# A change to a kernel

A Trainium2 kernel in raw Bass. Each change is traced through the code before it is run; then its result is given, and at the end why.

## The reference

~~~python
import numpy as np
import jax
import jax.numpy as jnp
def _softmax(x, axis=-1):
    return jax.nn.softmax(x, axis=axis)
def _gelu(x):
    return jax.nn.gelu(x, approximate=True)
def _silu(x):
    return jax.nn.silu(x)
def _sigmoid(x):
    return jax.nn.sigmoid(x)
def _layernorm(x, axis=-1, eps=1e-05):
    m = jnp.mean(x, axis=axis, keepdims=True)
    v = jnp.var(x, axis=axis, keepdims=True)
    return (x - m) / jnp.sqrt(v + eps)
def _scatter_add(tgt, idx, src, axis=0):
    return tgt.at[idx].add(src)
def _segment_sum(src, seg, n):
    return jax.ops.segment_sum(src, seg, n)
kernel_name = 'mk_adj_resnorm_d2_adj_r2_647bff'
def setup_inputs(seed: int=0):
    np.random.seed(seed)
    _w = jnp.asarray
    def _rec_inputs():
        import jax
        import jax.numpy as jnp
        _gk = jax.random.key(seed)
        x = -0.0002928 + 1 * jax.random.normal(jax.random.fold_in(_gk, 1), (2048, 512), jnp.float32)
        _w = (1.0 + jnp.arange(2048, dtype=jnp.float32)) ** (-0.5)
        _w = _w / _w.mean()
        _pij = jnp.clip(0.0078125 * _w[:, None] * _w[None, :], 0.0, 1.0)
        _a = jax.random.uniform(jax.random.fold_in(_gk, 2), (2048, 2048)) < _pij
        _af = _a.astype(jnp.float32)
        adj = _af
        return (x, adj)
    x, adj = _rec_inputs()
    def _L0_gnn_setup():
        import jax, jax.numpy as jnp
        import numpy as np
        N = 2048
        D_IN = 512
        H = 16
        DH = D_IN // H
        ALPHA = 0.2
        MASK_VAL = -65500.0
        key = jax.random.key(seed)
        ks = jax.random.split(key, 7)
        x = jax.random.normal(ks[0], (N, D_IN), dtype=jnp.float32)
        adj = jax.random.randint(ks[1], (N, N), 0, 2).astype(jnp.float32)
        s = 1.0 / np.sqrt(D_IN)
        W_seq = jax.random.normal(ks[2], (D_IN, D_IN), dtype=jnp.float32) * s
        a1 = jax.random.normal(ks[3], (DH,), dtype=jnp.float32) / np.sqrt(DH)
        a2 = jax.random.normal(ks[4], (DH,), dtype=jnp.float32) / np.sqrt(DH)
        W_out = jax.random.normal(ks[5], (D_IN, D_IN), dtype=jnp.float32) * s
        b_out = jax.random.normal(ks[6], (D_IN,), dtype=jnp.float32) * 0.01
        return {'x': x, 'adj': adj, 'W_seq': W_seq, 'a1': a1, 'a2': a2, 'W_out': W_out, 'b_out': b_out}
    _L0_gnn_all = _L0_gnn_setup()
    _L0_gnn_in = {k: v for k, v in _L0_gnn_all.items() if k in ('W_seq', 'a1', 'a2', 'W_out', 'b_out')}
    del _L0_gnn_all
    def _L1_gnn_setup():
        import jax, jax.numpy as jnp
        import numpy as np
        N = 4096
        D = 512
        def adjacent_mat(adj):
            adj = adj + jnp.eye(adj.shape[0], dtype=adj.dtype)
            deg = jnp.sum(adj, axis=1)
            dinv = jnp.where(deg > 0, deg ** (-0.5), 0.0).astype(adj.dtype)
            return dinv[:, None] * adj * dinv[None, :]
        key = jax.random.key(seed)
        k1, k2 = jax.random.split(key)
        x = jax.random.normal(k1, (N, D), dtype=jnp.float32)
        Coefficient2 = 1e-08 * jnp.ones((N, N), dtype=jnp.float32)
        A = jax.random.uniform(k2, (N, N), dtype=jnp.float32)
        return {'x': x, 'Coefficient2': Coefficient2, 'A': A}
    _L1_gnn_all = _L1_gnn_setup()
    _L1_gnn_in = {k: v for k, v in _L1_gnn_all.items() if k in ()}
    del _L1_gnn_all
    return {'x': x, 'adj': adj, 'L0_gnn_W_seq': _L0_gnn_in['W_seq'], 'L0_gnn_a1': _L0_gnn_in['a1'], 'L0_gnn_a2': _L0_gnn_in['a2'], 'L0_gnn_W_out': _L0_gnn_in['W_out'], 'L0_gnn_b_out': _L0_gnn_in['b_out']}
def reference(x, adj, L0_gnn_W_seq, L0_gnn_a1, L0_gnn_a2, L0_gnn_W_out, L0_gnn_b_out):
    import jax
    import jax.numpy as jnp
    def _L0_gnn_ref(x, adj, W_seq, a1, a2, W_out, b_out):
        import jax, jax.numpy as jnp
        import numpy as np
        N = 2048
        D_IN = 512
        H = 16
        DH = D_IN // H
        ALPHA = 0.2
        MASK_VAL = -65500.0
        seq = (x @ W_seq).reshape(N, H, DH)
        score1 = jnp.einsum('nhd,d->hn', seq, a1)
        score2 = jnp.einsum('nhd,d->hn', seq, a2)
        scores = score1[:, :, None] + score2[:, None, :]
        scores = jax.nn.leaky_relu(scores, negative_slope=ALPHA)
        scores = scores + (1.0 - adj)[None, :, :] * MASK_VAL
        attn = jax.nn.softmax(scores, axis=-1)
        hidden = jnp.einsum('hij,jhd->ihd', attn, seq).reshape(N, D_IN)
        hidden = hidden @ W_out + b_out
        return jax.nn.elu(hidden)
    def _L1_gnn_ref(x, Coefficient2, A):
        import jax, jax.numpy as jnp
        import numpy as np
        N = 4096
        D = 512
        def adjacent_mat(adj):
            adj = adj + jnp.eye(adj.shape[0], dtype=adj.dtype)
            deg = jnp.sum(adj, axis=1)
            dinv = jnp.where(deg > 0, deg ** (-0.5), 0.0).astype(adj.dtype)
            return dinv[:, None] * adj * dinv[None, :]
        A_c = jax.lax.stop_gradient(A)
        adj = adjacent_mat((A_c + A_c.T) * 0.5)
        y = Coefficient2 @ adj
        y = y @ x
        return y
    x = _layernorm(x + _L0_gnn_ref(x, adj, L0_gnn_W_seq, L0_gnn_a1, L0_gnn_a2, L0_gnn_W_out, L0_gnn_b_out), axis=-1)
    x = _layernorm(x + _L1_gnn_ref(x, adj, adj), axis=-1)
    return x
_drawn_inputs = setup_inputs
def setup_inputs(seed=0):
    import zlib
    import numpy as np
    out = dict(_drawn_inputs(seed))
    spreads = {}
    factors = {}
    for name, (base, spread) in spreads.items():
        noise = np.random.default_rng([zlib.crc32(name.encode()), seed]).standard_normal(out[name].shape)
        drawn = base * np.exp(spread * noise) if base else spread * noise
        out[name] = jnp.asarray(drawn.astype(out[name].dtype))
    for name, factor in factors.items():
        out[name] = (out[name] * factor).astype(out[name].dtype)
    return out
~~~

## The kernel

This version passes the check below. Parts that the changes do not touch are left out, as marked.

~~~python
import numpy as np
import concourse.bass as bass
from concourse import mybir
from contextlib import ExitStack
def gat_then_normalised_adjacency(nc, x, adj, w_seq, a1, a2, w_out, b_out, out, s1_rows, nonempty_row, seq_copy):
    f32, bf16, f16 = mybir.dt.float32, mybir.dt.bfloat16, mybir.dt.float16
    i8, i32, f8 = mybir.dt.int8, mybir.dt.int32, mybir.dt.float8e4
    ALU, ACT, AX = mybir.AluOpType, mybir.ActivationFunctionType, mybir.AxisListType
    P = 128
    N, D = x.shape
    NT = N // P
    H = 16
    DH = D // H
    DV = DH + 1
    KC = D // P
    SLOPE = 0.2
    MASKED = -65500.0
    EPS = 1e-5
# ... lines 19 to 38 stand in the diff
            return ctx.enter_context(nc.sbuf_tensor(name, shape, dt))
        def sem(name):
            return ctx.enter_context(nc.semaphore(name))
        MT = sb("MT", [P, NT, N], i8)
        MT8 = MT[:, :, :].bitcast(f8)
        MT32 = MT[:, :, :].bitcast(i32)
        SEQ = sb("SEQ", [P, NT, H, DV], f32)
# ... lines 46 to 53 stand in the diff
        Z = RZ[:, 0:2048].bitcast(i8).rearrange("p (s n) -> p s n", s=NZ)
        Z32 = RZ[:, 0:2048].bitcast(i32).rearrange("p (s n) -> p s n", s=NZ)
        ZD = RZ[:, 2048:3072].bitcast(i8).rearrange("p (s n) -> p s n", s=2)
        ZD32 = RZ[:, 2048:3072].bitcast(i32).rearrange("p (s n) -> p s n", s=2)
        S1B = RZ[:, 4096:8192].rearrange("p (u n) -> p u n", u=2)
        adj_b = RZ[:, 0:2048].bitcast(bf16).rearrange("p (u n) -> p u n", u=2)
        mask_b = RZ[:, 2048:4096].bitcast(bf16).rearrange("p (u n) -> p u n", u=2)
        WS = RZ[:, 4096:6144].rearrange("p (k d) -> p k d", k=KC)
        xs = RZ[:, 6144:7168].rearrange("p (u d) -> p u d", u=2)
        xT = RZ[:, 7168:8192].rearrange("p (u d) -> p u d", u=2)
        WO = RZ[:, 4096:6144].rearrange("p (k d) -> p k d", k=KC)
        wk = RZ[:, 0:4096].rearrange("p (b u d) -> p b u d", b=4, u=2)
        hT, xr, vv, ee = wk[:, 0], wk[:, 1], wk[:, 2], wk[:, 3]
        wk2 = RZ[:, 6144:8192].rearrange("p (b u d) -> p b u d", b=2, u=2)
        rr, v2x = wk2[:, 0], wk2[:, 1]
        PNB = 2 * NT * 6 * DV
        RP = sb("RP", [P, 3 * NT * P], f32)
# ... lines 71 to 78 stand in the diff
        CSA = RP[:, PNB // 4:PNB // 4 + N // 2].bitcast(bf16)
        APN = RP[:, 0:2 * NT * P].rearrange("p (u t i) -> p u t i", u=2, t=NT)
        S2P = RP[:, 2 * NT * P:3 * NT * P].bitcast(bf16).rearrange("p (u t i) -> p u t i", u=2, t=NT)
        W5 = sb("W5", [P, 4, D], f32)
        WAtmp = W5[:, :, :].rearrange("p k (h d) -> p (k h) d", d=DH)
        BB = W5[:, 0, :]
        HC = W5[:, 2:4, :]
        s1T = W5[0:H, :, :].rearrange("p k d -> p (k d)")
        lw, yw = W5[:, 0:2, :], W5[:, 2:4, :]
        idf = sb("idf", [P, P], f32)
        idb = sb("idb", [P, P], bf16)
        id2 = sb("id2", [P, P], bf16)
        mone = sb("mone", [P, 1], f32)
# ... lines 92 to 100 stand in the diff
        red = sb("red", [P, 2, H], f32)
        WID = sb("WID", [P, 4], f32)
# ... lines 103 to 109 stand in the diff
        DINV = sb("DINV", [P, NT], f32)
        DSX = sb("DSX", [P, NT], f32)
        DSZ = sb("DSZ", [P, NT], f32)
        DSL = sb("DSL", [P, NT], f32)
        NEr = sb("NEr", [NT, P], i8)
        RD = sb("RD", [P, NT], f32)
        AV = sb("AV", [P, 2, DH], f32)
        WA = sb("WA", [P, KC, 2 * H], f32)
        bst = sb("bst", [P, 2, 6], f32)
        mv = sb("mv", [P, 2, 2], f32)
        vps = sb("vps", [P, 2], f32)
# ... lines 121 to 127 stand in the diff
        x_in = [sem(f"x_in{u}") for u in range(2)]
        adj_in = [sem(f"adj_in{u}") for u in range(2)]
        xT_ps = sem("xT_ps")
        xT_sb = sem("xT_sb")
        wa_done = sem("wa_done")
# ... lines 133 to 172 left out
        texp_in = sem("texp_in")
        texp_out = sem("texp_out")
        tabs_done = sem("tabs_done")
        ne_sb = sem("ne_sb")
        ne_stored = sem("ne_stored")
# ... lines 178 to 184 stand in the diff
        z_ready = sem("z_ready")
# ... lines 186 to 194 stand in the diff
        pow_done = sem("pow_done")
        row_done = sem("row_done")
        dscale = sem("dscale")
        wout_in = sem("wout_in")
        bb_in = sem("bb_in")
# ... lines 200 to 227 left out
        class Steps:
            def __init__(self, s):
                self.s, self.n, self.made = s, 0, 0
            def mark(self, ins):
                ins.then_inc(self.s, 1)
                self.n = self.n + 1
                self.made = self.made + 1
            def wait(self, eng):
                eng.wait_ge(self.s, self.n)
            def enter(self, i, start, per):
                self.base, self.start, self.per, self.made = self.n, start, per, 0
                self.n = i * per + (self.base - start * per)
            def leave(self, end):
                assert self.made == self.per
# ... lines 242 to 249 stand in the diff
            for i, a in enumerate((a1, a2)):
                sp.dma_start(AV[:, i, :], a.rearrange("(o d) -> o d", o=1).broadcast_to([P, DH])).then_inc(a_in, 16)
            def load_x(t, u):
                sp.dma_start(xs[:, u, :], x[DS(t * P, P), :]).then_inc(x_in[u], 16)
            def load_adj(t, u):
# ... lines 255 to 258 left out
            with sp.Fori(1, NT // 2) as p:
# ... lines 260 to 270 left out
            def load_s1(h, u):
                sp.dma_start(S1B[:, u, :], s1_rows[DS(h, 1), :].broadcast_to([P, N])).then_inc(s1b_in[u], 16)
# ... lines 273 to 276 left out
            sp.dma_start(NEB[:, :], nonempty_row.rearrange("(o n) -> o n", o=1).broadcast_to([P, N])).then_inc(ne_in, 16)
            sp.wait_ge(tabs_done, 1)
            sp.dma_start(seq_copy[:, :], SEQ[:, :, :, :].rearrange("p t h d -> p (t h d)")).then_inc(seq_stored, 16)
            with sp.Fori(1, H // 2) as p:
                for u in range(2):
                    h = p * 2 + u
                    sp.wait_ge(z_ready, h * NV - NV)
                    sp.wait_ge(g_ready, h * NT - NT)
                    load_s1(h, u)
            sp.wait_ge(z_ready, (H - 1) * NV)
            sp.wait_ge(g_ready, (H - 1) * NT)
            sp.dma_start(WO, w_out.rearrange("(k p) d -> p k d", p=P)).then_inc(wout_in, 16)
            sp.dma_start(BB, b_out.rearrange("(o d) -> o d", o=1).broadcast_to([P, D])).then_inc(bb_in, 16)
# ... lines 290 to 303 left out
            sp.wait_ge(g_ready, H * NT)
# ... lines 305 to 309 left out
            sp.wait_ge(g_used, H * NT + NG)
# ... lines 311 to 313 left out
            with sp.Fori(1, NT // 2) as p:
# ... lines 315 to 318 left out
            with sp.Fori(1, NT // 2) as p:
# ... lines 320 to 323 left out
            with sp.Fori(0, NT // 2) as p:
# ... lines 325 to 331 left out
        def _(gp):
            own = Steps(pool)
            own.mark(gp.memset(idf[:, :], 0.0))
            own.mark(gp.memset(idb[:, :], 0.0))
            own.mark(gp.memset(id2[:, :], 0.0))
            own.mark(gp.memset(mone[:, :], -1.0))
            gp.memset(ones[:, :], 1.0).then_inc(consts, 1)
            gp.memset(CSA, 0.0).then_inc(consts, 1)
            gp.memset(mhalf[:, :], -0.5).then_inc(consts, 1)
            own.wait(gp)
            for m, one in ((idf, 1.0), (idb, 1.0), (id2, 2.0)):
                gp.affine_select(out=m[:, :], in_=m[:, :], compare_op=ALU.not_equal, fill=one, base=0,
# ... lines 344 to 371 stand in the diff
            gp.tensor_copy(FLAG[:, :], WID[:, 3:4]).then_inc(flag_ready, 1)
            def rstd_of(t, u, ready, done):
                gp.wait_ge(ready, t + 1)
                gp.tensor_tensor(rstd[:, u:u + 1], vps[:, u:u + 1], mhalf[:, 0:1], ALU.pow).then_inc(done, 1)
            def x_minus_1(t, u):
                gp.wait_ge(xr_in[u], (t - u) * 8 + 16)
                gp.tensor_tensor(xr[:, u, :], xr[:, u, :], mone[:, :].broadcast_to([P, D]), ALU.add).then_inc(xm_done, 1)
# ... lines 379 to 381 left out
            with gp.Fori(1, NT // 2) as p:
# ... lines 383 to 386 left out
            with gp.Fori(0, NT // 2) as p:
# ... lines 388 to 390 left out
        def _(pe):
            mm, tr = nc.tensor.matmul, nc.tensor.transpose
            pe.wait_ge(consts, 6)
            def x_transpose(t, u):
                pe.wait_ge(x_in[u], (t - u) * 8 + 16)
                for k in range(KC):
                    last = tr(pb[u][:, k * P:(k + 1) * P], xs[:, u, k * P:(k + 1) * P], idf[:, :])
                last.then_inc(xT_ps, 1)
            def seq_product(t, u, bank_used=True, bank4_used=True, wa=False):
# ... lines 400 to 402 left out
                for k in range(KC):
                    last = mm(pb[2 + u][:, :], xT[:, u, k * P:(k + 1) * P], WS[:, k, :], start=(k == 0), stop=(k == KC - 1))
                last.then_inc(seq_ps, 1)
                if wa:
                    pe.wait_ge(wa_done, 1)
                if bank4_used:
                    pe.wait_ge(s_sb, t)
                for k in range(KC):
                    last = mm(pb[4][:, 0:2 * H], xT[:, u, k * P:(k + 1) * P], WA[:, k, :], start=(k == 0), stop=(k == KC - 1))
                last.then_inc(s_ps, 1)
            def mask_tiles(t, u, banks_used=True):
                pe.wait_ge(mask_done, t + 1)
                for half, (ps, evacuated, bank) in enumerate(((mtA_ps, mtA_sb, 5), (mtB_ps, mtB_sb, 6))):
# ... lines 416 to 418 left out
                    for jj in range(HALF):
                        j = half * HALF + jj
                        last = tr(bk[:, jj * P:(jj + 1) * P], mask_b[:, u, j * P:(j + 1) * P], idb[:, :])
                    last.then_inc(ps, 1)
# ... lines 423 to 430 left out
            with pe.Fori(1, NT // 2 - 1) as p:
# ... lines 432 to 443 left out
            for t in range(NT):
                last = tr(pb[t // 4][0:H, (t % 4) * P:(t % 4 + 1) * P], S1[:, :, t], idf[:, :])
                if t % 4 == 3:
                    last.then_inc(s1T_ps, 1)
            tr(pb[4][0:NT, 0:P], EMP[:, :], idf[:, :]).then_inc(ne_ps, 1)
            pe.wait_ge(tiles_added, NT)
            for j in range(NT):
                last = mm(pb[7][:, j:j + 1], CSA[:, j * P:(j + 1) * P], ones[:, 0:1], start=True, stop=True)
            last.then_inc(col_ps, 1)
            pe.wait_ge(s1T_sb, KC)
            pe.wait_ge(ne_sb, 1)
# ... lines 455 to 478 stand in the diff
                    pe.wait_ge(gen_diag, h + 1)
                    for k in range(4):
                        last = mm(pb[k][:, :], onesf, WT[:, k * 512:(k + 1) * 512], start=True, stop=True)
                    last.then_inc(gen_s2_ps, 1)
                    with pe.Fori(0, NT) as t:
                        pe.wait_ge(gen_exp, h * NT + t + 1)
                        for j in range(NT):
                            last = tr(pb[j // 4][:, (j % 4) * P:(j % 4 + 1) * P], SCO[:, j * P:(j + 1) * P], idf[:, :])
                        last.then_inc(gen_wt_ps, 1)
                        pe.wait_ge(gen_wt_sb, h * NT + t + 1)
                        for j in range(NT):
                            last = mm(pb[4][:, 0:DV], WT[:, j * P:(j + 1) * P],
                                      SEQ[:, j, DS(h, 1), :].rearrange("p o d -> p (o d)"), start=(j == 0), stop=(j == NT - 1))
                        last.then_inc(gen_res_ps, 1)
# ... lines 493 to 498 left out
            def hid_transpose(t, u):
                for k in range(KC):
                    last = tr(pb[u][:, k * P:(k + 1) * P], HC[:, u, k * P:(k + 1) * P], idf[:, :])
                last.then_inc(hT_ps, 1)
            def out_product(t, u, bank_used=True):
# ... lines 504 to 506 left out
                for k in range(KC):
                    last = mm(pb[2 + u][:, :], hT[:, u, k * P:(k + 1) * P], WO[:, k, :], start=(k == 0), stop=(k == KC - 1))
                last.then_inc(o_ps, 1)
# ... lines 510 to 518 left out
            with pe.Fori(1, NT // 2 - 1) as p:
# ... lines 520 to 527 left out
            def product(t, u, stationary, moving, done, each=None):
                for j in range(NT):
                    if each is not None:
                        pe.wait_ge(each, j + 1)
                    for l in range(2):
                        last = mm(pb[4 + 2 * u + l][:, :], stationary(j), moving[:, l, j, :],
                                  start=(j == 0), stop=(j == NT - 1))
                last.then_inc(done, 1)
            def y_product(t, u, each=None):
                pe.wait_ge(s2_done, t + 1)
# ... lines 538 to 544 stand in the diff
                for u in range(2):
                    pe.wait_ge(yv_done, p * 2 + (u - 1))
                    y_product(p * 2 + u, u)
            for t in range(NT):
# ... lines 549 to 554 left out
        def _(sc):
            A = nc.scalar.activation
            def cast_adj(t, u, fresh=False):
# ... lines 558 to 561 left out
                A(adj_b[:, u, :], adj_f[:, u, :], ACT.Copy, accum_out=RS[:, u:u + 1]).then_inc(adjb_done, 1)
            def evacuate(t, u):
                sc.wait_ge(seq_ps, t + 1)
                A(SEQ[:, DS(t, 1), :, 0:DH].rearrange("p o h d -> p (o h) d"),
                  pb[2 + u][:, :].rearrange("p (h d) -> p h d", d=DH), ACT.Copy).then_inc(seq_sb, 1)
                sc.wait_ge(mtA_ps, t + 1)
                A(MT[:, 0:HALF, DS(t * P, P)],
                  pb[5][:, :].bitcast(bf16).rearrange("p (j i) -> p j i", i=P), ACT.Copy).then_inc(mtA_sb, 1)
# ... lines 570 to 572 left out
            with sc.Fori(1, NT // 2) as p:
                for u in range(2):
                    cast_adj(p * 2 + u, u)
                    evacuate(p * 2 + (u - 1), 1 - u)
            evacuate(NT - 1, 1)
            for k in range(KC):
                sc.wait_ge(s1T_ps, k + 1)
# ... lines 580 to 626 stand in the diff
                    sc.wait_ge(o_ps, t - 1)
                A(hT[:, u, :], pb[u][:, :], ACT.Copy).then_inc(hT_sb, 1)
            def copy_hid(t, u, fresh=False):
                if not fresh:
                    sc.wait_ge(hT_ps, t - 1)
                A(HC[:, u, :].rearrange("p (h d) -> p h d", d=DH),
                  SEQ[:, DS(t, 1), :, 0:DH].rearrange("p o h d -> p (o h) d"), ACT.Copy).then_inc(hc_done, 1)
            def elu_exp(t, u):
                sc.wait_ge(v_added, t + 1)
                A(ee[:, u, :], vv[:, u, :], ACT.Exp).then_inc(ex_done, 1)
            def scale_x(t, u, fresh=False):
# ... lines 638 to 640 left out
                A(v2x[:, u, :], X1[:, DS(t, 1), 0:D].rearrange("p o d -> p (o d)"), ACT.Copy,
                  scale=DSX[:, DS(t, 1)]).then_inc(v2x_done, 1)
            def high_x(t, u):
                sc.wait_ge(v2x_done, t + 1)
                A(XH[:, 0, DS(t, 1), :].rearrange("p o d -> p (o d)"), v2x[:, u, :], ACT.Copy, scale=UNSPLIT).then_inc(xh_done, 1)
            def general_exponentials():
                with sc.Fori(0, H) as h:
                    sc.wait_ge(gen_s2_ps, h + 1)
                    for k in range(4):
                        A(S2B[:, k * 512:(k + 1) * 512], pb[k][:, :], ACT.Copy).then_inc(gen_s2_sb, 1)
                    with sc.Fori(0, NT) as t:
                        sc.wait_ge(gen_max, h * NT + t + 1)
                        A(SCO, SCO, ACT.Exp, bias=NEGM).then_inc(gen_exp, 1)
                        sc.wait_ge(gen_wt_ps, h * NT + t + 1)
                        for k in range(3):
                            A(WT[:, k * 512:(k + 1) * 512], pb[k][:, :], ACT.Copy)
                        A(WT[:, 3 * 512:4 * 512], pb[3][:, :], ACT.Copy).then_inc(gen_wt_sb, 1)
                sc.wait_ge(gen_head, H)
            sc.wait_ge(g_ready, H * NT)
# ... lines 660 to 663 left out
            sc.wait_ge(g_used, H * NT + NG)
# ... lines 665 to 686 left out
            def low_y(t, u, fresh=False):
# ... lines 688 to 690 left out
                A(lw[:, u, :], pb[5 + 2 * u][:, :], ACT.Copy, scale=DSL[:, DS(t, 1)]).then_inc(yl_done, 1)
            def high_z(t, u):
                sc.wait_ge(yv_done, t + 1)
                A(ZH[:, 0, DS(t, 1), :].rearrange("p o d -> p (o d)"), yw[:, u, :], ACT.Copy, scale=UNSPLIT).then_inc(zh_done, 1)
# ... lines 695 to 698 left out
            with sc.Fori(1, NT // 2) as p:
# ... lines 700 to 702 left out
            def low_o(t, u, free, free_at):
                sc.wait_ge(o2_ps, t + 1)
                sc.wait_ge(free, free_at)
                A(lw[:, u, :], pb[5 + 2 * u][:, :], ACT.Copy, scale=UNSPLIT / ZS).then_inc(ol_done, 1)
            for u in range(2):
                low_o(u, u, yv_done, NT)
            with sc.Fori(1, NT // 2) as p:
# ... lines 710 to 712 left out
        def _(ve):
# ... lines 714 to 716 left out
            ve.wait_ge(a_in, 32)
            ws_v = WS.rearrange("p k (h d) -> p (k h) d", d=DH)
            for i in range(2):
                own.mark(V.tensor_tensor(WAtmp, ws_v, AV[:, i, :].unsqueeze(1).broadcast_to([P, KC * H, DH]), ALU.mult))
# ... lines 721 to 727 stand in the diff
                    ve.wait_ge(s_ps, t - 1)
                V.tensor_copy(xT[:, u, :], pb[u][:, :]).then_inc(xT_sb, 1)
            def prologue_tile(t, u, fresh=False, more=True, more_fresh=False):
                ve.wait_ge(adjb_done, t + 1)
                own.mark(V.tensor_scalar(EMP[:, DS(t, 1)], RS[:, u:u + 1], 0.0, None, ALU.is_equal))
                V.tensor_copy(ROW[:, DS(t, 1)], RS[:, u:u + 1]).then_inc(row_done, 1)
                own.wait(ve)
                if not fresh:
                    ve.wait_ge(mtB_ps, t - 1)
                V.tensor_scalar(mask_b[:, u, :], adj_b[:, u, :], EMP[:, DS(t, 1)], ONE8, ALU.max, ALU.mult).then_inc(mask_done, 1)
                if not fresh or u:
                    ve.wait_ge(tiles_added, t)
                V.tensor_tensor(CSA, CSA, adj_b[:, u, :], ALU.add).then_inc(tiles_added, 1)
                ve.wait_ge(s_ps, t + 1)
                V.tensor_copy(TAB[:, 0:2, :, DS(t, 1)].rearrange("p e h o -> p e (h o)"),
                              pb[4][:, 0:2 * H].rearrange("p (e h) -> p e h", e=2)).then_inc(s_sb, 1)
# ... lines 744 to 746 left out
                V.tensor_reduce(VMT[:, DS(t, 1), :].rearrange("p o h -> p (o h)"),
                                SEQ[:, DS(t, 1), :, 0:DH].rearrange("p o h d -> p (o h) d"), AX.X, ALU.max,
                                apply_absolute_value=True).then_inc(vm_done, 1)
                ve.wait_ge(mtB_ps, t + 1)
                V.tensor_copy(MT[:, HALF:NT, DS(t * P, P)],
                              pb[6][:, :].bitcast(bf16).rearrange("p (j i) -> p j i", i=P)).then_inc(mtB_sb, 1)
# ... lines 753 to 756 left out
            with ve.Fori(1, NT // 2 - 1) as p:
                own.enter(p, 1, 2)
                for u in range(2):
                    prologue_tile(p * 2 + u, u)
                own.leave(NT // 2 - 1)
# ... lines 762 to 764 left out
            V.tensor_reduce(red[:, 0, :], VMT.rearrange("p t h -> p h t"), AX.X, ALU.max).then_inc(red_done, 1)
            ve.wait_ge(s_sb, NT)
            V.tensor_reduce(red[:, 1, :], S2, AX.X, ALU.max).then_inc(red_done, 1)
            ve.wait_ge(ne_ps, 1)
            V.tensor_scalar(NEr[:, :], pb[4][0:NT, 0:P], 1.0, None, ALU.subtract).then_inc(ne_sb, 1)
            ve.wait_ge(allred, 1)
# ... lines 771 to 781 stand in the diff
            own.mark(V.reciprocal(RV[:, :], VM[:, :]))
            own.wait(ve)
            own.mark(V.tensor_scalar(RV[:, :], RV[:, :], TOP * SPLIT, None, ALU.mult))
            own.wait(ve)
            rvb = RV[:, :].unsqueeze(2).broadcast_to([P, H, NT])
            ve.wait_ge(texp_out, 1)
            own.mark(V.tensor_tensor(EE, EE, rvb, ALU.mult))
# ... lines 789 to 852 stand in the diff
            own.wait(ve)
# ... lines 854 to 861 stand in the diff
            own.wait(ve)
            own.mark(V.tensor_reduce(WID[:, 0:1], RV[:, :], AX.X, ALU.min))
            own.wait(ve)
            own.mark(V.tensor_scalar(WID[:, 1:2], WID[:, 0:1], -SPREAD, None, ALU.is_ge))
            own.wait(ve)
            V.tensor_scalar(WID[:, 2:3], WID[:, 1:2], -1.0, 1.0, ALU.mult, ALU.add).then_inc(spread_done, 1)
            ve.wait_ge(pow_done, 1)
            own.mark(V.scalar_tensor_tensor(DINV[:, :], ROW[:, :], 0.0, DINV[:, :], ALU.is_gt, ALU.mult))
            own.wait(ve)
            V.tensor_scalar(DSX[:, :], DINV[:, :], XS * SPLIT, None, ALU.mult).then_inc(dscale, 1)
# ... lines 872 to 886 stand in the diff
                V.memset(onesf, 1.0).then_inc(gen_scores, 1)
                with ve.Fori(0, H) as h:
                    own_h = lambda s: s[:, DS(h, 1), :].rearrange("p o t -> p (o t)")
                    V.tensor_scalar(S2C, own_h(S2), -1.0, None, ALU.mult).then_inc(gen_rcp, 1)
                    ve.wait_ge(gen_rcp, h * 2 + 1)
                    V.tensor_tensor(WT.rearrange("p (t i) -> p t i", t=NT), idf[:, :].unsqueeze(1).broadcast_to([P, NT, P]),
                                    S2C.unsqueeze(2).broadcast_to([P, NT, P]), ALU.mult).then_inc(gen_diag, 1)
                    ve.wait_ge(gen_s2_sb, h * 4 + 4)
                    V.memset(NEGM, 0.0)
                    with ve.Fori(0, NT) as t:
                        s1 = S1[:, DS(h, 1), DS(t, 1)].rearrange("p o t -> p (o t)")
                        V.tensor_scalar(SCO, S2B, s1, None, ALU.add).then_inc(gen_sum, 1)
                        ve.wait_ge(gen_adj_in, h * (16 * NT) + t * 16 + 16)
                        V.tensor_scalar(ADJ, ADJ, 1.0, -MASKED, ALU.subtract, ALU.mult).then_inc(gen_sum, 1)
                        ve.wait_ge(gen_sum, h * (2 * NT) + t * 2 + 2)
                        V.scalar_tensor_tensor(SCO, SCO, SLOPE, SCO, ALU.mult, ALU.max).then_inc(gen_leaky, 1)
                        ve.wait_ge(gen_leaky, h * NT + t + 1)
                        V.tensor_tensor(SCO, SCO, ADJ, ALU.add).then_inc(gen_scores, 1)
# ... lines 905 to 907 left out
                        V.tensor_copy(RES[:, DS(t, 1), :].rearrange("p o d -> p (o d)"), pb[4][:, 0:DV]).then_inc(gen_res, 1)
                    ve.wait_ge(gen_res, h * NT + NT)
                    V.reciprocal(RD[:, :], RES[:, :, DH]).then_inc(gen_rcp, 1)
                    ve.wait_ge(gen_rcp, h * 2 + 2)
                    V.scalar_tensor_tensor(SEQ[:, :, DS(h, 1), 0:DH].rearrange("p t o d -> p t (o d)"), RES[:, :, 0:DH],
                                           VM[:, DS(h, 1)], RD[:, :].unsqueeze(2).broadcast_to([P, NT, DH]),
                                           ALU.mult, ALU.mult).then_inc(gen_head, 1)
# ... lines 915 to 918 left out
            def restore_and_add(t, u, fresh=False):
                mt32 = MT32[:, :, DS(t * (P // 4), P // 4)]
                own.mark(V.tensor_tensor(mt32, mt32, NEB32[:, DS(t * (P // 4), P // 4)].unsqueeze(1).broadcast_to([P, NT, P // 4]),
                                         ALU.bitwise_and))
                own.wait(ve)
# ... lines 924 to 927 left out
                own.wait(ve)
                diag = S2P[:, u, DS(t, 1), :].rearrange("p o i -> p (o i)")
                V.tensor_tensor(diag, diag, id2[:, :], ALU.add).then_inc(s2_done, 1)
# ... lines 931 to 1054 left out
~~~

## The check

Each version is built for the chip and then run in the instruction-level simulator with its race detector on. The run must end, and the outputs must be finite and agree with the reference within bounds. A version can fail by a data race, a semaphore race, a deadlock, NaN or inf, wrong values, a read of memory that it has not written, or a refusal by the build. The simulator fills memory that was never written with NaN and refuses most reads of bytes that still belong to an earlier tile.

## Change 1, to the kernel above

~~~diff
--- before.py
+++ after.py
@@ -19,20 +19,22 @@
     ONE8 = 56.0
     SPLIT = 2.0 ** 11
     UNSPLIT = 1.0 / SPLIT
-    TOP = 2.0 ** 14
+    TOP = 2.0 ** 15
     XS = 2.0 ** 9
     ZS = 2.0 ** 4
-    SPREAD = 17.0
-    NG = 8
+    SPREAD = 11.0
+    CLAMP = 20.0
+    NG = 16
     NZ = 4
     OWN = (1, 4, 6, 9, 12, 14)
     NV = NT - len(OWN)
-    IB = 3
-    NB = -(-NT // IB)
+    IB = 4
+    NB = NT // IB
+    CW = 3 * DV
     HALF = NT // 2
     ACTZ = [j for j in range(NT) if j not in OWN]
-    AT_SUMS, AT_HIGH, AT_LOW, AT_HID = 5, 8, 10, 13
-    assert (2 * NV) % NZ == 0 and (2 * NT) % NG == 0
+    AT_EVAC, AT_HIGH, AT_LOW, AT_HID = 7, 8, 11, 13
+    assert CW * IB <= 512 and 2 * NB == 8
     ctx = ExitStack()
     with ctx:
         def sb(name, shape, dt):
@@ -46,8 +48,8 @@
         X1 = SEQ[:, :, :, :].rearrange("p t h d -> p t (h d)")
         RG = sb("RG", [P, 8192], f32)
         adj_f = RG[:, 0:2 * N].rearrange("p (u n) -> p u n", u=2)
-        G32 = RG[:, 0:4096].bitcast(i32).rearrange("p (s n) -> p s n", s=NG)
-        G8 = RG[:, 0:4096].bitcast(f8).rearrange("p (s n) -> p s n", s=NG)
+        G32 = RG[:, :].bitcast(i32).rearrange("p (s n) -> p s n", s=NG)
+        G8 = RG[:, :].bitcast(f8).rearrange("p (s n) -> p s n", s=NG)
         XH = RG[:, :].bitcast(f16).rearrange("p (l t d) -> p l t d", l=2, t=NT)
         RZ = sb("RZ", [P, 8192], f32)
         ZH = RZ[:, :].bitcast(f16).rearrange("p (l t d) -> p l t d", l=2, t=NT)
@@ -71,8 +73,9 @@
         assert PNB // 2 + NT * 5 * DV <= 3 * NT * P
         PN = RP[:, 0:PNB // 2].bitcast(f16).rearrange("p (u t c d) -> p u t c d", u=2, t=NT, c=6)
         o = PNB // 2
-        T = RP[:, o:o + NT * 2 * DV].rearrange("p (t e d) -> p t e d", t=NT, e=2)
-        o += NT * 2 * DV
+        VMT = RP[:, o:o + NT * H].rearrange("p (t h) -> p t h", t=NT)
+        T = RP[:, o:o + NT * DV].rearrange("p (t d) -> p t d", t=NT)
+        o += NT * DV
         V2 = RP[:, o:o + NT * 2 * DV].rearrange("p (t e d) -> p t e d", t=NT, e=2)
         o += NT * 2 * DV
         ND = RP[:, o:o + NT * DV].rearrange("p (t d) -> p t d", t=NT)
@@ -92,9 +95,8 @@
         ones = sb("ones", [P, NT], bf16)
         NEB = sb("NEB", [P, N], i8)
         NEB32 = NEB[:, :].bitcast(i32)
-        TAB = sb("TAB", [P, 6, H, NT], f32)
-        S1, S2, EE, FF, AA, BBT = (TAB[:, i] for i in range(6))
-        VMT = T[:, :, 0, 0:H]
+        TAB = sb("TAB", [P, 5, H, NT], f32)
+        S1, S2, EE, FF, RHO = (TAB[:, i] for i in range(5))
         VC = sb("VC", [P, 2 * H], f32)
         VM, C2 = VC[:, 0:H], VC[:, H:2 * H]
         RV = sb("RV", [P, H], f32)
@@ -103,7 +105,6 @@
         FLAG = sb("FLAG", [P, 1], mybir.dt.int32)
         S2B, SCO, ADJ, WT = (RG[:, i * N:(i + 1) * N] for i in range(4))
         onesf, S2C, NEGM, RES = RP[:, 0:P], RP[:, P:P + NT], RP[:, P + NT:P + NT + 1], RP[:, 2 * P:2 * P + NT * DV].rearrange("p (t d) -> p t d", t=NT)
-        KB = sb("KB", [P, 2, NT], f32)
         RS = sb("RS", [P, 2], f32)
         ROW = sb("ROW", [P, NT], f32)
         EMP = sb("EMP", [P, NT], f32)
@@ -121,7 +122,8 @@
         rstd = sb("rstd", [P, 2], f32)
         mhalf = sb("mhalf", [P, NT], f32)
         RMAX = bass.bass_isa.ReduceOp.max
-        pb = [ctx.enter_context(nc.psum_tensor(f"bank{i}", [P, 512], f32)) for i in range(8)]
+        PS = ctx.enter_context(nc.psum_tensor("bank", [P, 8, 512], f32))
+        pb = [PS[:, i, :] for i in range(8)]
         consts = sem("consts")
         wseq_in = sem("wseq_in")
         a_in = sem("a_in")
@@ -178,7 +180,6 @@
         ne_in = sem("ne_in")
         ne_ps = sem("ne_ps")
         s1b_in = [sem(f"s1b_in{u}") for u in range(2)]
-        kb_ready = sem("kb_ready")
         v2_ready = sem("v2_ready")
         hi_ready = sem("hi_ready")
         pn_ready = sem("pn_ready")
@@ -186,9 +187,7 @@
         zd_ready = sem("zd_ready")
         g_ready = sem("g_ready")
         g_used = sem("g_used")
-        lo_out = sem("lo_out")
-        bank_free = sem("bank_free")
-        comb_ready = sem("comb_ready")
+        banks_free = sem("banks_free")
         hid_done = sem("hid_done")
         hc_done = sem("hc_done")
         deg_done = sem("deg_done")
@@ -242,8 +241,10 @@
                 self.n = self.base + (end - self.start) * self.per
         block = ctx.enter_context(nc.Block())
         DS = bass.ds
-        def sums(b, n):
-            return pb[b][:, 0:n * 4 * DV].rearrange("p (i e l d) -> p i e l d", i=n, e=2, l=2)
+        def sums(u, c):
+            return PS[:, u * NB:(u + 1) * NB, 0:IB * CW].rearrange("p b (i c d) -> p b i c d", i=IB, c=3)[:, :, :, c, :]
+        def rows(m):
+            return m.rearrange("p (b i) d -> p b i d", i=IB)
         @block.sync
         def _(sp):
             sp.dma_start(WS, w_seq.rearrange("(k p) d -> p k d", p=P)).then_inc(wseq_in, 16)
@@ -344,28 +345,19 @@
                                  pattern=[[-1, P]], channel_multiplier=1).then_inc(consts, 1)
             gp.wait_ge(red_done, 2)
             gp.partition_all_reduce(VC[:, :], red[:, :, :].rearrange("p e h -> p (e h)"), P, RMAX).then_inc(allred, 1)
-            def prep(h, u, first=False):
-                if not (first and u == 0):
+            def prep(h):
+                if h >= 1:
                     gp.wait_ge(pn_ready, h)
-                if not first:
-                    gp.wait_ge(g_used, h * NT + (NG - NT))
-                    gp.wait_ge(z_ready, h * NV - NV)
-                    gp.wait_ge(g_ready, h * NT - NT)
-                gp.tensor_copy(KB[:, u, :], S2[:, DS(h, 1), :].rearrange("p o t -> p (o t)")).then_inc(kb_ready, 1)
-                seq_h = SEQ[:, :, DS(h, 1), :].rearrange("p t o d -> p t (o d)")
                 for e, tab in enumerate((EE, FF)):
-                    w = tab[:, DS(h, 1), :].rearrange("p o t -> p (o t)").unsqueeze(2).broadcast_to([P, NT, DV])
-                    gp.tensor_tensor(V2[:, :, e, :], seq_h, w, ALU.mult).then_inc(v2_ready, 1)
+                    gp.tensor_tensor(V2[:, :, e, :], SEQ[:, :, h, :], tab[:, h, :].unsqueeze(2).broadcast_to([P, NT, DV]),
+                                     ALU.mult).then_inc(v2_ready, 1)
             gp.wait_ge(tabs_done, 1)
-            prep(0, 0, True)
-            prep(1, 1, True)
-            prep(2, 0)
+            prep(0)
+            prep(1)
             gp.wait_ge(deg_done, 1)
             gp.tensor_tensor(DINV[:, :], DINV[:, :], mhalf[:, :], ALU.pow).then_inc(pow_done, 1)
-            with gp.Fori(1, H // 2 - 1) as p:
-                for u in range(2):
-                    prep(p * 2 + (u + 1), 1 - u)
-            prep(H - 1, 1)
+            for h in range(2, H):
+                prep(h)
             gp.wait_ge(spread_done, 1)
             own.mark(gp.partition_all_reduce(WID[:, 3:4], WID[:, 2:3], P, RMAX))
             own.wait(gp)
@@ -455,24 +447,23 @@
             pe.wait_ge(mtA_sb, NT)
             pe.wait_ge(mtB_sb, NT)
             pe.sem_inc(g_used, NG)
-            for p in range(H // 2):
-                for u in range(2):
-                    h = p * 2 + u
-                    pe.wait_ge(pn_ready, h + 1)
-                    for j in range(NT):
-                        s = (u * NT + j) % NG
-                        pe.wait_ge(g_ready, h * NT + (j + 1))
-                        for i in range(NT):
-                            bank, c = i // IB, (i % IB) * 4 * DV
-                            if j == 0 and i % IB == 0:
-                                pe.wait_ge(bank_free, h * NB + (bank + 1))
-                            mm(pb[bank][:, c:c + 4 * DV], G8[:, s, i * P:(i + 1) * P],
-                               PN[:, u, j, 0:4, :].rearrange("p c d -> p (c d)"),
-                               start=(j == 0 and i % IB == 0), stop=(j == NT - 1), skip_group_check=True)
-                            last = mm(pb[bank][:, c + 2 * DV:c + 4 * DV], MT8[:, j, i * P:(i + 1) * P],
-                                      PN[:, u, j, 4:6, :].rearrange("p c d -> p (c d)"),
-                                      start=False, stop=(j == NT - 1), skip_group_check=True)
-                        last.then_inc(g_used, 1)
+            for h in range(H):
+                u = h % 2
+                pe.wait_ge(pn_ready, h + 1)
+                if h >= 2:
+                    pe.wait_ge(banks_free, h - 1)
+                for j in range(NT):
+                    s = (h * NT + j) % NG
+                    pe.wait_ge(g_ready, h * NT + (j + 1))
+                    high, low, edge = (PN[:, u, j, c:c + 2, :].rearrange("p c d -> p (c d)") for c in (0, 2, 4))
+                    for i in range(NT):
+                        bank, c = u * NB + i // IB, (i % IB) * CW
+                        step, mask = G8[:, s, i * P:(i + 1) * P], MT8[:, j, i * P:(i + 1) * P]
+                        mm(pb[bank][:, c:c + 2 * DV], step, high, start=(j == 0 and i % IB == 0), stop=(j == NT - 1),
+                           skip_group_check=True)
+                        mm(pb[bank][:, c:c + 2 * DV], step, low, start=False, stop=(j == NT - 1), skip_group_check=True)
+                        last = mm(pb[bank][:, c + DV:c + 3 * DV], mask, edge, start=False, stop=(j == NT - 1), skip_group_check=True)
+                    last.then_inc(g_used, 1)
             def general_products():
                 pe.wait_ge(gen_seq_in, 16)
                 with pe.Fori(0, H) as h:
@@ -538,7 +529,7 @@
                 product(t, u, lambda j: S2P[:, u, j, :], XH, y_ps, each=each)
             def o_product(t, u, each=None):
                 product(t, u, lambda j: MT8[:, j, t * P:(t + 1) * P], ZH, o2_ps, each=each)
-            pe.wait_ge(bank_free, (H + 1) * NB)
+            pe.wait_ge(banks_free, H)
             y_product(0, 0, each=xl_done)
             y_product(1, 1)
             with pe.Fori(1, NT // 2) as p:
@@ -580,47 +571,31 @@
                 A(s1T[:, k * 512:(k + 1) * 512], pb[k][0:H, :], ACT.Copy).then_inc(s1T_sb, 1)
             sc.wait_ge(texp_in, 1)
             A(FF, EE, ACT.Exp, scale=SLOPE).then_inc(act, 1)
-            A(AA, AA, ACT.Exp, scale=1.0 - SLOPE).then_inc(act, 1)
-            A(BBT, BBT, ACT.Exp, scale=SLOPE - 1.0).then_inc(act, 1)
-            sc.wait_ge(act, 3)
+            A(RHO, RHO, ACT.Exp, scale=1.0 - SLOPE).then_inc(act, 1)
+            sc.wait_ge(act, 2)
             A(EE, EE, ACT.Exp).then_inc(texp_out, 1)
-            def low_sums(h, first=False):
-                sc.wait_ge(g_used, h * NT + (NT + NG))
-                if not first:
-                    sc.wait_ge(comb_ready, h)
-                for b in range(NB):
-                    n = min(IB, NT - b * IB)
-                    A(T[:, b * IB:b * IB + n, :, :], sums(b, n)[:, :, :, 1, :], ACT.Copy, scale=UNSPLIT).then_inc(lo_out, 1)
-            def high_operands(h, u):
+            def high_operands(h):
                 sc.wait_ge(v2_ready, h * 2 + 2)
-                A(PN[:, u, :, 0:5:4, :], V2[:, :, :, :], ACT.Copy, scale=UNSPLIT).then_inc(hi_ready, 1)
-            def att_head(h, u, lows=2, first=False, last=False):
+                if h >= 2:
+                    sc.wait_ge(g_used, NG + (h - 1) * NT)
+                A(PN[:, h % 2, :, 0:5:4, :], V2[:, :, :, :], ACT.Copy).then_inc(hi_ready, 1)
+            def att_head(h):
+                u = h % 2
                 sc.wait_ge(s1b_in[u], (h - u) * 8 + 16)
-                sc.wait_ge(kb_ready, h + 1)
                 for j in range(NT):
                     if j in ACTZ:
-                        n = ACTZ.index(j)
-                        if n >= NZ:
-                            sc.wait_ge(g_ready, h * NT + (ACTZ[n - NZ] + 1))
-                        elif not first:
-                            sc.wait_ge(g_ready, h * NT + (ACTZ[n - NZ] + 1 - NT))
-                        A(Z[:, (u * NV + n) % NZ, :], S1B[:, u, :], ACT.Sign, bias=KB[:, u, j:j + 1], scale=-1.0).then_inc(z_ready, 1)
-                    if j == AT_SUMS and lows:
-                        low_sums(h - 1, first=(lows == 1))
-                    if j == AT_HIGH and not last:
-                        high_operands(h + 1, 1 - u)
+                        m = h * NV + ACTZ.index(j)
+                        if m >= NZ:
+                            sc.wait_ge(g_ready, (m - NZ) // NV * NT + ACTZ[(m - NZ) % NV] + 1)
+                        A(Z[:, m % NZ, :], S1B[:, u, :], ACT.Sign, bias=S2[:, h, j:j + 1], scale=-1.0).then_inc(z_ready, 1)
+                    if j == AT_HIGH and h < H - 1:
+                        high_operands(h + 1)
             sc.wait_ge(mtA_ps, NT)
             sc.wait_ge(mtB_ps, NT)
             sc.wait_ge(col_ps, 1)
-            high_operands(0, 0)
-            att_head(0, 0, lows=0, first=True)
-            att_head(1, 1, lows=1)
-            with sc.Fori(1, H // 2 - 1) as p:
-                for u in range(2):
-                    att_head(p * 2 + u, u)
-            att_head(H - 2, 0)
-            att_head(H - 1, 1, last=True)
-            low_sums(H - 1)
+            high_operands(0)
+            for h in range(H):
+                att_head(h)
             def move_hT(t, u, fresh=False):
                 sc.wait_ge(hT_ps, t + 1)
                 if not fresh:
@@ -721,7 +696,7 @@
                 own.wait(ve)
                 own.mark(V.tensor_reduce(WA[:, :, i * H:(i + 1) * H], WAtmp, AX.X, ALU.add))
                 own.wait(ve)
-            V.memset(KB[:, :, :], 0.0).then_inc(wa_done, 1)
+            V.memset(RD[:, :], 1.0).then_inc(wa_done, 1)
             def move_xT(t, u, fresh=False):
                 ve.wait_ge(xT_ps, t + 1)
                 if not fresh:
@@ -771,11 +746,9 @@
             c2b = C2[:, :].unsqueeze(2).broadcast_to([P, H, NT])
             own.mark(V.tensor_scalar(VM[:, :], VM[:, :], 1e-30, None, ALU.max))
             own.mark(V.tensor_tensor(EE, S2, c2b, ALU.subtract))
-            own.mark(V.tensor_tensor(AA, S1, c2b, ALU.add))
-            own.wait(ve)
-            own.mark(V.tensor_scalar(BBT, AA, 0.0, None, ALU.max))
-            own.wait(ve)
-            own.mark(V.tensor_scalar(AA, AA, 0.0, None, ALU.min))
+            own.mark(V.tensor_tensor(RHO, S1, c2b, ALU.add))
+            own.wait(ve)
+            own.mark(V.tensor_scalar(RHO, RHO, -CLAMP, CLAMP, ALU.max, ALU.min))
             own.wait(ve)
             V.tensor_scalar(S2, S2, -1.0, None, ALU.mult).then_inc(texp_in, 1)
             own.mark(V.tensor_copy(SEQ[:, :, :, DH], VM[:, :].unsqueeze(1).broadcast_to([P, NT, H])))
@@ -789,64 +762,62 @@
             own.mark(V.tensor_tensor(FF, FF, rvb, ALU.mult))
             own.wait(ve)
             V.memset(RD[:, :], 1.0).then_inc(tabs_done, 1)
-            def low_operands(h, u):
+            def low_operands(h):
+                u = h % 2
                 ve.wait_ge(hi_ready, h + 1)
-                own.mark(V.scalar_tensor_tensor(PN[:, u, :, 1, :], PN[:, u, :, 0, :], -SPLIT, V2[:, :, 0, :], ALU.mult, ALU.add))
-                own.mark(V.scalar_tensor_tensor(PN[:, u, :, 5, :], PN[:, u, :, 4, :], -SPLIT, V2[:, :, 1, :], ALU.mult, ALU.add))
-                own.wait(ve)
-                V.tensor_scalar(PN[:, u, :, 2:4, :].rearrange("p t c d -> p t (c d)"),
-                                PN[:, u, :, 4:6, :].rearrange("p t c d -> p t (c d)"), -1.0, None, ALU.mult).then_inc(pn_ready, 1)
-            def high_sums(h):
-                for b in range(NB):
-                    n = min(IB, NT - b * IB)
-                    ve.wait_ge(lo_out, h * NB + (b + 1))
-                    V.tensor_tensor(T[:, b * IB:b * IB + n, :, :], sums(b, n)[:, :, :, 0, :], T[:, b * IB:b * IB + n, :, :],
-                                    ALU.add).then_inc(bank_free, 1)
-            def combine(h):
-                ve.wait_ge(bank_free, h * NB + 2 * NB)
-                for e, tab in enumerate((AA, BBT)):
-                    w = tab[:, DS(h, 1), :].rearrange("p o t -> p (o t)").unsqueeze(2).broadcast_to([P, NT, DV])
-                    own.mark(V.tensor_tensor(T[:, :, e, :], T[:, :, e, :], w, ALU.mult))
-                own.wait(ve)
-                V.tensor_tensor(ND[:, :, :], T[:, :, 0, :], T[:, :, 1, :], ALU.add).then_inc(comb_ready, 1)
+                own.mark(V.tensor_tensor(PN[:, u, :, 2:6:3, :], V2[:, :, :, :], PN[:, u, :, 0:5:4, :], ALU.subtract))
+                own.wait(ve)
+                V.tensor_scalar(PN[:, u, :, 1:4:2, :], PN[:, u, :, 4:6, :], -1.0, None, ALU.mult).then_inc(pn_ready, 1)
+            def scale_sums(h):
+                ve.wait_ge(g_used, NG + (h + 1) * NT)
+                own.mark(V.tensor_tensor(rows(T), sums(h % 2, 0), rows(RHO[:, h, :].unsqueeze(2).broadcast_to([P, NT, DV])), ALU.mult))
+            def add_sums(h):
+                own.wait(ve)
+                own.mark(V.tensor_tensor(rows(T), sums(h % 2, 1), rows(T), ALU.add))
+            def add_low_sums(h):
+                own.wait(ve)
+                V.tensor_tensor(rows(ND), sums(h % 2, 2), rows(T), ALU.add).then_inc(banks_free, 1)
+            def norms(h):
+                ve.wait_ge(banks_free, h + 1)
+                own.mark(V.reciprocal(RD[:, :], ND[:, :, DH]))
             def hidden_head(h):
-                ve.wait_ge(comb_ready, h + 1)
-                own.mark(V.reciprocal(RD[:, :], ND[:, :, DH]))
-                own.wait(ve)
-                V.scalar_tensor_tensor(SEQ[:, :, DS(h, 1), 0:DH].rearrange("p t o d -> p t (o d)"), ND[:, :, 0:DH],
-                                       VM[:, DS(h, 1)], RD[:, :].unsqueeze(2).broadcast_to([P, NT, DH]),
+                own.wait(ve)
+                V.scalar_tensor_tensor(SEQ[:, :, h, 0:DH], ND[:, :, 0:DH],
+                                       VM[:, h:h + 1], RD[:, :].unsqueeze(2).broadcast_to([P, NT, DH]),
                                        ALU.mult, ALU.mult).then_inc(hid_done, 1)
-            def att_head(h, u, first=False, last=False):
+            def att_head(h):
+                u = h % 2
                 ve.wait_ge(s1b_in[u], (h - u) * 8 + 16)
-                ve.wait_ge(kb_ready, h + 1)
                 def own_step(m):
-                    d = u * len(OWN) + m
-                    V.tensor_scalar(ZD[:, d % 2, :], S1B[:, u, :], KB[:, u, OWN[m]:OWN[m] + 1], -1.0,
+                    V.tensor_scalar(ZD[:, (h * len(OWN) + m) % 2, :], S1B[:, u, :], S2[:, h, OWN[m]:OWN[m] + 1], -1.0,
                                     ALU.is_gt, ALU.mult).then_inc(zd_ready, 1)
                 for j in range(NT):
-                    s = (u * NT + j) % NG
+                    s = (h * NT + j) % NG
                     if j + 1 in OWN:
                         own_step(OWN.index(j + 1))
                     ve.wait_ge(g_used, h * NT + (j + 1))
                     if j in ACTZ:
-                        n = ACTZ.index(j)
-                        ve.wait_ge(z_ready, h * NV + (n + 1))
-                        V.tensor_tensor(G32[:, s, :], Z32[:, (u * NV + n) % NZ, :], MT32[:, j, :], ALU.bitwise_and).then_inc(g_ready, 1)
+                        m = h * NV + ACTZ.index(j)
+                        ve.wait_ge(z_ready, m + 1)
+                        V.tensor_tensor(G32[:, s, :], Z32[:, m % NZ, :], MT32[:, j, :], ALU.bitwise_and).then_inc(g_ready, 1)
                     else:
-                        m = OWN.index(j)
-                        ve.wait_ge(zd_ready, h * len(OWN) + (m + 1))
-                        V.tensor_tensor(G32[:, s, :], ZD32[:, (u * len(OWN) + m) % 2, :], MT32[:, j, :], ALU.bitwise_and).then_inc(g_ready, 1)
-                    if j == AT_SUMS and not first:
-                        high_sums(h - 1)
-                    if j == AT_LOW and not last:
-                        low_operands(h + 1, 1 - u)
-                    if j == AT_HID and not first:
-                        combine(h - 1)
+                        m = h * len(OWN) + OWN.index(j)
+                        ve.wait_ge(zd_ready, m + 1)
+                        V.tensor_tensor(G32[:, s, :], ZD32[:, m % 2, :], MT32[:, j, :], ALU.bitwise_and).then_inc(g_ready, 1)
+                    if h > 0 and j == AT_EVAC:
+                        scale_sums(h - 1)
+                    if h > 0 and j == AT_EVAC + 1:
+                        add_sums(h - 1)
+                    if h > 0 and j == AT_EVAC + 2:
+                        add_low_sums(h - 1)
+                    if h > 0 and j == AT_EVAC + 3:
+                        norms(h - 1)
+                    if j == AT_LOW and h < H - 1:
+                        low_operands(h + 1)
+                    if h > 0 and j == AT_HID:
                         hidden_head(h - 1)
             ve.wait_ge(adjb_done, NT)
-            low_operands(0, 0)
-            ve.sem_inc(bank_free, NB)
-            att_head(0, 0, first=True)
+            low_operands(0)
             ve.wait_ge(col_ps, 1)
             ve.wait_ge(row_done, NT)
             own.mark(V.tensor_tensor(ROW[:, :], pb[7][:, 0:NT], ROW[:, :], ALU.add))
@@ -854,8 +825,9 @@
             own.mark(V.tensor_scalar(ROW[:, :], ROW[:, :], 0.5, 1.0, ALU.mult, ALU.add))
             own.wait(ve)
             V.tensor_scalar(DINV[:, :], ROW[:, :], 1e-30, None, ALU.max).then_inc(deg_done, 1)
+            att_head(0)
             ve.wait_ge(seq_stored, 16)
-            att_head(1, 1)
+            att_head(1)
             own.mark(V.tensor_reduce(RV[:, :], S2, AX.X, ALU.max))
             own.wait(ve)
             own.mark(V.scalar_tensor_tensor(RV[:, :], RV[:, :], -1.0, C2[:, :], ALU.mult, ALU.subtract))
@@ -872,15 +844,12 @@
             V.tensor_scalar(DSZ[:, :], DINV[:, :], 0.5 / XS * ZS * SPLIT, None, ALU.mult).then_inc(dscale, 1)
             V.tensor_scalar(DSL[:, :], DINV[:, :], 0.5 / XS * ZS, None, ALU.mult).then_inc(dscale, 1)
             ve.wait_ge(dscale, 3)
-            with ve.Fori(1, H // 2 - 1) as p:
-                own.enter(p, 1, 10)
-                for u in range(2):
-                    att_head(p * 2 + u, u)
-                own.leave(H // 2 - 1)
-            att_head(H - 2, 0)
-            att_head(H - 1, 1, last=True)
-            high_sums(H - 1)
-            combine(H - 1)
+            for h in range(2, H):
+                att_head(h)
+            scale_sums(H - 1)
+            add_sums(H - 1)
+            add_low_sums(H - 1)
+            norms(H - 1)
             hidden_head(H - 1)
             def general_scores():
                 ve.wait_ge(g_used, H * NT + NG)
~~~

### Trace

1. Hunks in order.
- Constants: TOP 2^14 to 2^15, SPREAD 11, new CLAMP, NG 16, IB 4, NB 4, CW 99, AT_* positions.
- G32/G8 cover all of RG. T shrinks to NT*DV and VMT becomes its own view of RP.
- TAB has 5 tables, with RHO in place of AA and BBT. KB is gone. PSUM is one tensor PS with views pb.
- Semaphores kb_ready, lo_out, bank_free and comb_ready go; banks_free comes. `sums` is redefined and `rows` is added.
- Pool: `prep` is unrolled, without the KB copy and three waits.
- PE: three matmuls per (j,i), banks u*4 to u*4+3; the wait before y_product changes.
- ACT: RHO exponential; low_sums goes; high_operands has no scale.
- DVE: RHO clamp, new low_operands, four evacuation steps, deg_done before att_head(0), heads unrolled.

2. Space in RP. PNB = 2*16*6*33 = 6336, so PN takes words 0..3168. VMT is 3168..3424, T 3168..3696, V2 3696..4752, ND 4752..5280, all under 6144. CSA is 1584..2608, over PN's u=1 half. Its last reader is the PE column sum; ACT waits `col_ps` 1 before `high_operands(0)`, so PN u=1 comes later. VMT is read by the DVE reduction that raises `red_done`; Pool waits `red_done` 2 before its all-reduce, and DVE waits `allred` 1 before T's first write. The layout holds.

3. G ring. 16 slots * 512 words = 8192, all of RG. Tile m waits `g_used >= m+1`. PE first adds 16, so tile 16 waits for 17, one tile consumed, slot 0. Tile 255 waits for 256, meaning 240 consumed, which includes tile 239 of slot 15. XH shares RG; its high half is in words 0..4096, where G already lived. ACT's `sc.wait_ge(g_used, H * NT + NG)` = 272 stands ahead of the later work; the lines around it are left out.

4. Z ring. NV = 10, NZ = 4. m = 4 waits g_ready 0 + ACTZ[0] + 1 = 1; m = 10 (h=1) uses m-4 = 6, ACTZ[6] = 10, waits 11. Tile 10 of head 0 is the reader of slot 2 = 10 % 4. Last: m = 159, m-4 = 155, head 15, ACTZ[5] = 8, waits 249. Right.

5. KB is replaced by S2. S2 is negated by DVE with `texp_in`; ACT waits it before the exponentials, and DVE waits `texp_out`, which follows. `Sign(-s1 - s2)` gives -1 for a positive score, and 0xFF & 0x38 leaves 1.0 in fp8; +1 gives 0x01 & 0x38 = 0. The sign path is sound.

6. Does PE overwrite sums still being read? Head 0 writes banks 0-3, head 1 writes 4-7. Head 2 waits `banks_free` 1, raised by add_low_sums(0), whose own.wait covers the two earlier readers. Head 15 waits 14, raised for head 13, same banks. Bank 7 also holds the column sums. DVE reads them with a mark and own.wait before att_head(0), and head 1 on PE needs pn_ready 2, made inside att_head(0). Bank 4's NEr read is covered by `pe.wait_ge(ne_sb, 1)`. No PSUM conflict.

7. Accumulation bits. The Trainium skill's PSUM page says a first-matmul flag clears the bits of the whole bank over the written quadrants, and later unflagged writes overwrite where clear. At i=0 the high product starts on columns 0:66; low adds; edge on 33:99 adds on 33:66 and overwrites 66:99. At i=1 columns 99:165 have clear bits and are overwritten. Four groups end at 396, within 512. Right.

8. Channels. ACT writes 0 and 4, the high parts. DVE writes 2 and 5 as V2 minus high, then 1 and 3 as minus 4 and 5. Block 0 is step·(0+2), block 1 is step·(1+3)+mask·4, block 2 is mask·5. RHO*block0+block1+block2 is the numerator divided by exp(0.2(s1+c2)), a factor that cancels in the row division. The algebra is right, provided that channel 0 is V2 rounded to f16 at V2's own scale.

9. Deadlock over the head loop? In att_head(h), high_operands(h+1) needs v2_ready 2h+4, from prep(h+1), which needs pn_ready h+1, made before. prep(2) also sits behind `deg_done`, now before att_head(0). scale_sums(h-1) at j=7 needs head h-1 consumed, whose G tiles are all issued and whose banks were freed in att_head(h-2+1) at the latest. V2 is rewritten by prep(1) only after pn_ready 1. No cycle.

10. hidden_head(0) overwrites SEQ of head 0 after `seq_stored`. RD's first reciprocal is after the `tabs_done` memset through gp and hi_ready. ND is covered by norms' banks_free wait. KB's memset is replaced by one on RD, still carrying wa_done. These close.

11. Does V2 fit in f16? The lines between the two DVE hunks are unchanged: `V.tensor_scalar(RV[:, :], RV[:, :], TOP * SPLIT, None, ALU.mult)`, then `EE, EE, rvb` and `FF, FF, rvb`. The hunk at 771 ends with the SEQ[..., DH] copy; the next begins at FF, line 789. So RV = 2^15 * 2^11 / VM = 2^26 / VM.

12. V2 column DH is VM * exp(s2-c2) * 2^26 / VM = exp(s2-c2) * 2^26. For the row that attains c2 this is 67,108,864. Before, `high_operands` had `scale=UNSPLIT`, giving 2^14, which fits. Now it is `A(PN[:, h % 2, :, 0:5:4, :], V2[:, :, :, :], ACT.Copy)` into f16, largest finite value 65504. Overflow starts at exp(s2-c2) > 0.00098, so s2-c2 > -6.93. With s2 of standard deviation near 1, nearly every row exceeds it.

13. Consequence. Channels 0 and 4 hold inf; channels 2 and 5 become V2 - inf = -inf; channels 1 and 3 get -inf and +inf. Matmul multiplies inf by the zeros of the mask, giving NaN, and adds +inf to -inf, also NaN. It reaches ND, RD and SEQ of head 0. The general path under FLAG might recompute hidden values, but SPREAD is 11 against an expected spread near 8, and the inf already exists on the way. The Trainium skill does not say whether a Copy to f16 saturates; a saturated value would give finite wrong results instead.

14. Weighing. Rings, banks, waits and layout hold. The one fault is certain on every schedule: the scale by UNSPLIT left the ACT copy while the factor SPLIT stayed in RV. It is first met at high_operands(0). The forecast is inf and then NaN, with wrong finite values as the lesser possibility.

Verdict before the run: it produces NaN or inf (chance of passing: 4 in 100).

### Result

The version produced NaN or inf.

~~~text
NonfiniteError: RP has 129154 nonfinite elements, 95.55072206439394%
~~~

## Why change 1 failed

Another version passed the same check. Against the failing version:

~~~diff
--- before.py
+++ after.py
@@ -754,7 +754,7 @@
             own.mark(V.tensor_copy(SEQ[:, :, :, DH], VM[:, :].unsqueeze(1).broadcast_to([P, NT, H])))
             own.mark(V.reciprocal(RV[:, :], VM[:, :]))
             own.wait(ve)
-            own.mark(V.tensor_scalar(RV[:, :], RV[:, :], TOP * SPLIT, None, ALU.mult))
+            own.mark(V.tensor_scalar(RV[:, :], RV[:, :], TOP, None, ALU.mult))
             own.wait(ve)
             rvb = RV[:, :].unsqueeze(2).broadcast_to([P, H, NT])
             ve.wait_ge(texp_out, 1)
~~~

The message counts 129154 nonfinite elements of RP at 95.55%, which makes 135168 in all, or 128 × 1056. That is the size of one write to `PN[:, h % 2, :, 0:5:4, :]` (16 × 2 × 33 per partition). The DVE subtract into `2:6:3` has the same size, so the ACT copy in `high_operands(0)`, which comes first, is the likely one.

The change drops `scale=UNSPLIT` from that copy and raises TOP to 2^15. The unchanged line `V.tensor_scalar(RV[:, :], RV[:, :], TOP * SPLIT, None, ALU.mult)` still puts 2^11 into both tables. RV is 2^26 / VM, so column DH of V2 for e=0 is 2^26·exp(s2−c2). PN is f16, whose largest finite value is 65504. In the passing kernel 2^14·2^11 met `scale=UNSPLIT` in the copy, and 2^14 fitted.

The repair replaces `TOP * SPLIT` by `TOP`, which bounds V2 by 2^15. This cures the overflow. The common factor cancels when ND is divided by its column DH.

The rule is f16's range, from the number format and the code. A chip would be harmed too: 2^26 does not fit, and saturation would leave wrong values instead of inf. Which of the two the chip gives is open (not run).

The trace in hindsight. The forecast was right. Steps 11 and 12 decided it, by carrying the unchanged `TOP * SPLIT` into a copy without its scale.

Step 9 is off by one in "banks were freed in att_head(h-2+1) at the latest": head h−1 waits `banks_free` h−2, and `add_low_sums(h-3)` raises that in `att_head(h-2)`. Its conclusion stands.

Step 13's signs hold for positive V2 only; a negative seq entry flips them. Its doubt about saturation is settled for the simulator, which gave nonfinite values. The standard deviation near 1 in step 12 and the spread near 8 in step 13 are guesses. Step 3 leaned on left-out lines around the 272 wait. The passing version has no second fault that the trace named.

To carry over. When a change removes a scale from a cast to f16 or moves it elsewhere, multiply out every factor from table to cast, unchanged lines between hunks included, and compare the largest value with 65504.
